# A change to a kernel

A Trainium2 kernel in Tile for eight cores. Each change is traced through the code before it is run; then its result is given, and at the end why.

## The inputs

From the reference program:

~~~python
kernel_name = 'mk_adj_preln_d2_adj_512_576a16'
~~~

The reference program's inputs, by name, type and shape, before any split over the cores:

~~~text
x: bfloat16 [4096, 512]
adj: bfloat16 [4096, 4096]
L0_gnn_Wq: bfloat16 [512, 512]
L0_gnn_bq: bfloat16 [512]
L0_gnn_Wk: bfloat16 [512, 512]
L0_gnn_bk: bfloat16 [512]
L0_gnn_Wv: bfloat16 [512, 512]
L0_gnn_bv: bfloat16 [512]
L1_gnn_weight: bfloat16 [512, 512]
L1_gnn_linear_i: bfloat16 [1, 8, 64]
L1_gnn_linear_j: bfloat16 [1, 8, 64]
~~~

## The kernel

This version passes the check below.

~~~python
import concourse.bass as bass
import concourse.tile as tile
from concourse import mybir
from concourse.libnrt import ArmIdentity, get_dma_mask_from_physical
from concourse.masks import make_identity
BF = mybir.dt.bfloat16
F32 = mybir.dt.float32
U32 = mybir.dt.uint32
I32 = mybir.dt.int32
ACT = mybir.ActivationFunctionType
OP = mybir.AluOpType
AX = mybir.AxisListType
P = 128
NT = 4
NR = 8
FT = 4
D = 512
N = 4096
EPS = 1e-5
NH = 8
HD = 64
NEG = 1e10
HALF_ULP = NEG / 2 ** 26
ND = 2
KG = 5
GROUPS = [list(range(8))]
def input_shard_spec():
    rows = (("core_a", "core_b", "hbm"), None)
    return {"x": rows, "adj": rows}
def kernel(tc: tile.TileContext, ins: dict, outs: list) -> None:
    nc = tc.nc
    x, adj = ins["x"], ins["adj"]
    wq, bq, wk = ins["L0_gnn_Wq"], ins["L0_gnn_bq"], ins["L0_gnn_Wk"]
    wv, bv, wg = ins["L0_gnn_Wv"], ins["L0_gnn_bv"], ins["L1_gnn_weight"]
    li, lj = ins["L1_gnn_linear_i"], ins["L1_gnn_linear_j"]
    out = outs[0]
    half_scale = 0.5 / (D ** 0.5)
    keep = tc.sbuf_pool(name="keep", bufs=1)
    psum = tc.psum_pool(name="psum", bufs=1)
    with keep as kp, psum as ps:
        def mm_ps(name):
            return ps.tile([P, 512], F32, tag="mm", bufs=3, name=name)
        def tp_ps(name):
            return ps.tile([P, 1024], BF, tag="tp", bufs=2, name=name)
        def pv_ps(name):
            return ps.tile([P, 512], F32, tag="pv", bufs=2, name=name)
        def acc_ps(name):
            return ps.tile([P, 512], F32, tag="acc", bufs=1, name=name)
        def chain_tp(name):
            return ps.tile([P, 1024], BF, tag="acc", bufs=1, name=name)
        def transpose_blocks(dst, src_bf, n):
            for k in range(n):
                nc.tensor.transpose(dst[:, k * P:(k + 1) * P], src_bf[:, k * P:(k + 1) * P], ident[:])
        ident = kp.tile([P, P], BF, name="ident")
        eps_pow = kp.tile([P, 2], F32, name="eps_pow")
        adj_sb = [kp.tile([P, N], BF, name=f"adj{t}") for t in range(NT)]
        hT = [kp.tile([P, NR, FT * P], BF, name=f"hT{t}") for t in range(NT)]
        hN = [kp.tile([P, NR, D], BF, name=f"hN{t}") for t in range(NT)]
        dT = [kp.tile([P, 32, P], BF, name=f"dT{t}") for t in range(ND)]
        bv_bc = kp.tile([P, D], BF, name="bv_bc")
        wv_sb = kp.tile([P, FT, D], BF, name="wv_sb")
        wg_sb = kp.tile([P, FT, D], BF, name="wg_sb")
        xr = [kp.tile([P, D], F32, name=f"xr{t}") for t in range(NT)]
        xo = [kp.tile([P, D], BF, name=f"xo{t}") for t in range(NT)]
        qT = kp.tile([P, FT, NT * P], BF, name="qT")
        cnt = kp.tile([P, NT, 4], F32, name="cnt")
        rcnt = kp.tile([P, NT], F32, name="rcnt")
        amax = kp.tile([P, NT], F32, name="amax")
        top = {t: kp.tile([P, 8], F32, name=f"top{t}") for t in range(ND, NT)}
        topw = {t: kp.tile([P, 8], F32, name=f"topw{t}") for t in range(ND, NT)}
        topi = {t: kp.tile([P, 8], U32, name=f"topi{t}") for t in range(ND, NT)}
        tmpi = {t: kp.tile([P, 8], U32, name=f"tmpi{t}") for t in range(ND, NT)}
        diag = {t: kp.tile([P, KG, P], BF, name=f"diag{t}") for t in range(ND, NT)}
        whd = nc.dram_tensor("whd", [NT, NR * P, D], BF)
        li_bc = kp.tile([P, D], BF, name="li_bc")
        lj_bc = kp.tile([P, D], BF, name="lj_bc")
        ones = kp.tile([P, P], BF, name="ones")
        ident_f = kp.tile([P, P], F32, name="ident_f")
        flag = kp.tile([1, 1], I32, name="flag")
        nc.gpsimd.memset(ones[:], 1.0)
        def p_tile(name):
            return kp.tile([P, 1024], BF, tag="p", bufs=5, name=name)
        def pT_tile(name):
            return kp.tile([P, 1024], BF, tag="pT", bufs=4, name=name)
        make_identity(nc, ident[:])
        nc.vector.memset(eps_pow[:], -0.5)
        def layer_norm_relu(pool, src, dst, tag, both):
            st = pool.tile([P, 6], F32, tag="st", bufs=2, name=f"st_{tag}")
            mv = pool.tile([P, 2], F32, tag="mv", bufs=2, name=f"mv_{tag}")
            rs = pool.tile([P, 2], F32, tag="rs", bufs=2, name=f"rs_{tag}")
            nc.vector.bn_stats(st[:], src)
            nc.vector.bn_aggr(mv[:], st[:])
            nc.vector.tensor_scalar_add(rs[:, 0:1], mv[:, 1:2], EPS)
            nc.gpsimd.tensor_tensor(rs[:, 0:1], rs[:, 0:1], eps_pow[:, 0:1], OP.pow)
            nc.vector.scalar_tensor_tensor(rs[:, 1:2], mv[:, 0:1], -1.0, rs[:, 0:1], OP.mult, OP.mult)
            if both:
                lo, hi = slice(0, D // 2), slice(D // 2, D)
                nc.scalar.activation(dst[:, lo], src[:, lo], ACT.Relu, bias=rs[:, 1:2], scale=rs[:, 0:1])
                nc.vector.tensor_scalar(dst[:, hi], src[:, hi], rs[:, 0:1], rs[:, 1:2], OP.mult, OP.add)
                nc.vector.tensor_scalar_max(dst[:, hi], dst[:, hi], 0.0)
            else:
                nc.scalar.activation(dst, src, ACT.Relu, bias=rs[:, 1:2], scale=rs[:, 0:1])
        def share(kind, t, name):
            return kp.tile([P, D], BF, tag=f"{kind}{t}", name=name)
        def hold(inst, until):
            tc.add_manual_dep(inst.ins, until.ins.name, mybir.DependencyInfo(mybir.DependencyClass.Sync, mybir.DependencyReason.DATA), reason="order")
            return inst
        def load_after(ins_, **kw):
            hold(nc.sync.dma_start(**kw), ins_)
        with tc.sbuf_pool(name="early", bufs=1) as ep:
            wq_sb = ep.tile([P, FT, D], BF, name="wq_sb")
            wk_sb = ep.tile([P, FT, D], BF, name="wk_sb")
            wkT = ep.tile([P, FT, D], BF, name="wkT")
            q1 = ep.tile([P, FT, NT * P], BF, name="q1")
            bq_sb = ep.tile([P, FT], BF, name="bq_sb")
            bqf = ep.tile([P, FT], F32, name="bqf")
            ho = [share("sh", t, f"ho{t}") for t in range(NT)]
            hTo = [share("sm", t, f"hTo{t}") for t in range(NT)]
            for t in range(NT):
                nc.sync.dma_start(out=xo[t][:], in_=x[t * P:(t + 1) * P, :])
            nc.sync.dma_start(out=wk_sb[:], in_=wk.rearrange("(a p) d -> p a d", p=P))
            nc.sync.dma_start(out=wq_sb[:], in_=wq.rearrange("(a p) d -> p a d", p=P))
            with nc.allow_non_contiguous_dma(reason="small bias column load"):
                nc.sync.dma_start(out=bq_sb[:], in_=bq[:].rearrange("(a p) -> p a", p=P))
            H = N // 2
            nc.sync.dma_start(out=adj_sb[0][:, :H], in_=adj[0:P, :H])
            warm = acc_ps("warm")
            for _ in range(36):
                nc.tensor.matmul(warm[:, :P], lhsT=ident[:], rhs=ident[:], start=True, stop=True)
            evac = []
            for g in range(2):
                st = ep.tile([P, 2, 6], F32, name=f"st{g}")
                mv = ep.tile([P, 2, 2], F32, name=f"mv{g}")
                rs = ep.tile([P, 2, 2], F32, name=f"rs{g}")
                for k in range(2):
                    nc.vector.bn_stats(st[:, k, :], xo[2 * g + k][:])
                    nc.vector.bn_aggr(mv[:, k, :], st[:, k, :])
                nc.vector.tensor_scalar_add(rs[:, :, 0], mv[:, :, 1], EPS)
                nc.gpsimd.tensor_tensor(rs[:, :, 0], rs[:, :, 0], eps_pow[:], OP.pow)
                nc.vector.scalar_tensor_tensor(rs[:, :, 1], mv[:, :, 0], -1.0, rs[:, :, 0], OP.mult, OP.mult)
                for k in range(2):
                    nc.scalar.activation(ho[2 * g + k][:], xo[2 * g + k][:], ACT.Relu, bias=rs[:, k, 1:2], scale=rs[:, k, 0:1])
            for t in range(NT):
                tp = tp_ps(f"tp_h{t}")
                transpose_blocks(tp, ho[t][:], FT)
                evac.append(nc.vector.tensor_copy(hTo[t][:], tp[:, :FT * P]))
            send = []
            with tc.collective(
                replica_groups=GROUPS,
                shared_outs=[b[:] for b in hT] + [b[:] for b in hN],
                sems=2 * NT,
            ) as cc:
                for t in range(NT):
                    cc.remote_dma_broadcast_einops(hT[t][:], hTo[t][:], remote_sem=cc.sems[t], repeat="R p f -> S p R f")
                for t in range(NT):
                    cc.remote_dma_broadcast_einops(hN[t][:], ho[t][:], remote_sem=cc.sems[NT + t], repeat="R p f -> S p R f")
                send = list(cc.triggers)
                for t in range(NT):
                    cc.wait_inc(cc.sems[t], 16, acquire=[hT[t][:]])
                for t in range(NT):
                    cc.wait_inc(cc.sems[NT + t], 16, acquire=[hN[t][:]])
            load_after(evac[0], out=adj_sb[0][:, H:], in_=adj[0:P, H:])
            load_after(evac[1], out=adj_sb[1][:], in_=adj[P:2 * P, :])
            load_after(send[2], out=adj_sb[2][:], in_=adj[2 * P:3 * P, :])
            load_after(send[3], out=wv_sb[:], in_=wv.rearrange("(a p) d -> p a d", p=P))
            load_after(send[3], out=bv_bc[:], in_=bv[:].unsqueeze(0).to_broadcast([P, D]))
            load_after(send[3], out=wg_sb[:], in_=wg.rearrange("(a p) d -> p a d", p=P))
            load_after(send[3], out=adj_sb[3][:], in_=adj[3 * P:4 * P, :])
            load_after(send[3], out=li_bc[:], in_=li.rearrange("o h k -> o (h k)").to_broadcast([P, D]))
            load_after(send[3], out=lj_bc[:], in_=lj.rearrange("o h k -> o (h k)").to_broadcast([P, D]))
            for dt_ in range(FT):
                tp = tp_ps("tp_w")
                for f in range(FT):
                    nc.tensor.transpose(tp[:, f * P:(f + 1) * P], wk_sb[:, f, dt_ * P:(dt_ + 1) * P], ident[:])
                nc.scalar.copy(wkT[:, dt_, :], tp[:, :D])
            nc.gpsimd.tensor_copy(bqf[:], bq_sb[:])
            HP = 2 * P
            for hb in range(2):
                cols = slice(hb * HP, (hb + 1) * HP)
                for g in range(FT):
                    pm = mm_ps("q1_ps")
                    for k in range(2):
                        for f in range(FT):
                            nc.tensor.matmul(pm[:, k * P:(k + 1) * P], lhsT=wq_sb[:, f, g * P:(g + 1) * P], rhs=hTo[hb * 2 + k][:, f * P:(f + 1) * P], start=f == 0, stop=f == FT - 1)
                    if g % 2:
                        nc.scalar.activation(q1[:, g, cols], pm[:, :HP], ACT.Identity, bias=bqf[:, g:g + 1], scale=1.0)
                    else:
                        nc.vector.tensor_scalar_add(q1[:, g, cols], pm[:, :HP], bqf[:, g:g + 1])
                for g in range(FT):
                    pm = mm_ps("q_ps")
                    for f in range(FT):
                        nc.tensor.matmul(pm[:, :HP], lhsT=wkT[:, f, g * P:(g + 1) * P], rhs=q1[:, f, cols], start=f == 0, stop=f == FT - 1)
                    if g % 2:
                        nc.scalar.mul(qT[:, g, cols], pm[:, :HP], half_scale)
                    else:
                        nc.vector.tensor_scalar_mul(qT[:, g, cols], pm[:, :HP], half_scale)
        for t in range(NT):
            nc.gpsimd.tensor_tensor(xr[t][:], xo[t][:], bv_bc[:], OP.add)
        with tc.sbuf_pool(name="work", bufs=1, reuse_waits="tile") as wp:
            s_tiles = {}
            started = {}
            def scores(it):
                for t in range(NT):
                    s_tiles[it, t] = wp.tile([P, N // 4], F32, tag="s", bufs=8, name="s")
                mx = wp.tile([P, 8], F32, tag="mx", bufs=2, name="mx")
                s_tiles[it, "mx"] = mx
            def score_chunk(it, t, hf):
                s, mx = s_tiles[it, t], s_tiles[it, "mx"]
                pm = mm_ps("s_ps")
                for f in range(FT):
                    nc.tensor.matmul(pm[:], lhsT=qT[:, f, it * P:(it + 1) * P], rhs=hT[t][:, hf * 4:hf * 4 + 4, f * P:(f + 1) * P], start=f == 0, stop=f == FT - 1)
                av = adj_sb[it][:].rearrange("p (r t j) -> p r t j", r=NR, t=NT)[:, hf * 4:hf * 4 + 4, t, :]
                c = t * 2 + hf
                nc.vector.tensor_tensor_reduce(
                    s[:, hf * 512:(hf + 1) * 512].rearrange("p (r j) -> p r j", r=4), pm[:].rearrange("p (r j) -> p r j", r=4), av,
                    scale=2.0, scalar=-3.0e38, op0=OP.add, op1=OP.max, accum_out=mx[:, c:c + 1])
            probs = {}
            def softmax_start(it):
                nm = wp.tile([P, 1], F32, tag="nm", bufs=2, name="nm")
                started[it] = nc.vector.tensor_reduce(nm[:], s_tiles[it, "mx"][:], axis=AX.X, op=OP.max, negate=True)
                den = wp.tile([P, 4], F32, tag="den", bufs=2, name="den")
                probs[it] = den, []
                for t in range(NT):
                    p = p_tile("p")
                    nc.scalar.activation(p[:], s_tiles[it, t][:], ACT.Exp, bias=nm[:], scale=1.0, accum_out=den[:, t:t + 1])
                    probs[it][1].append(p)
            def softmax_pv(it, fill=lambda n: None):
                if it not in probs:
                    softmax_start(it)
                last = it == NT - 1
                den, p_tiles = probs[it]
                dsum = wp.tile([P, 1], F32, tag="dsum", bufs=2, name="dsum")
                pv = pv_ps("pv")
                for t in range(NT):
                    tp = tp_ps("tp_p")
                    transpose_blocks(tp, p_tiles[t][:], NR)
                    pT = pT_tile("pT")
                    (nc.scalar.copy if it >= 2 else nc.vector.tensor_copy)(pT[:], tp[:])
                    for r in range(NR):
                        nc.tensor.matmul(pv[:], lhsT=pT[:, r * P:(r + 1) * P], rhs=hN[t][:, r, :], start=t == 0 and r == 0, stop=t == NT - 1 and r == NR - 1)
                nc.vector.reduce_sum(dsum[:], den[:], axis=AX.X)
                nc.vector.reciprocal(dsum[:], dsum[:])
                ph = share("sm", 0, "ph")
                lo, hi = slice(0, D // 2), slice(D // 2, D)
                if last:
                    nc.scalar.mul(ph[:, lo], pv[:, lo], dsum[:])
                    nc.vector.tensor_scalar_mul(ph[:, hi], pv[:, hi], dsum[:])
                else:
                    nc.scalar.mul(ph[:], pv[:], dsum[:])
                fill(3)
                tp = chain_tp("tp_ph")
                for f in range(FT):
                    nc.tensor.transpose(tp[:, f * P:(f + 1) * P], ph[:, f * P:(f + 1) * P], ident[:])
                phT = share("sm", 1, "phT")
                nc.vector.tensor_copy(phT[:], tp[:, :D])
                fill(1)
                po = acc_ps("po")
                for f in range(FT):
                    nc.tensor.matmul(po[:], lhsT=phT[:, f * P:(f + 1) * P], rhs=wv_sb[:, f, :], start=f == 0, stop=f == FT - 1)
                nc.vector.tensor_tensor(xr[it][:], po[:], xr[it][:], OP.add)
                fill(16)
                h2 = share("sm", 2, "h2")
                layer_norm_relu(wp, xr[it][:], h2[:], f"b{it}", last)
                tp = chain_tp("tp_h2")
                for f in range(FT):
                    nc.tensor.transpose(tp[:, f * P:(f + 1) * P], h2[:, f * P:(f + 1) * P], ident[:])
                h2T = share("sm", 3, "h2T")
                nc.vector.tensor_copy(h2T[:], tp[:, :D])
                fill(3)
                po = acc_ps("wh_ps")
                for f in range(FT):
                    nc.tensor.matmul(po[:], lhsT=h2T[:, f * P:(f + 1) * P], rhs=wg_sb[:, f, :], start=f == 0, stop=f == FT - 1)
                if last:
                    nc.scalar.copy(who[it][:, lo], po[:, lo])
                    nc.vector.tensor_copy(who[it][:, hi], po[:, hi])
                else:
                    nc.scalar.copy(who[it][:], po[:])
            who = [share("sh", t, f"who{t}") for t in range(NT)]
            def mask_tile(name):
                return kp.tile([P, 1024], BF, tag="fb", bufs=2, name=name)
            def top_mask(t, after):
                m1 = mask_tile("m1")
                hold(nc.vector.tensor_tensor(m1[:], adj_sb[t][:, :1024], adj_sb[t][:, 1024:2048], OP.max), after)
                nc.vector.tensor_tensor(m1[:], m1[:], adj_sb[t][:, 2048:3072], OP.max)
                nc.vector.tensor_tensor(m1[:], m1[:], adj_sb[t][:, 3072:], OP.max)
                nc.vector.reduce_max(amax[:, t:t + 1], m1[:], axis=AX.X)
                for b in range(4):
                    dm = mask_tile("dm")
                    nc.vector.tensor_scalar(dm[:], adj_sb[t][:, b * 1024:(b + 1) * 1024], amax[:, t:t + 1], 0.0, OP.is_ge, OP.add, accum_out=cnt[:, t, b:b + 1])
                    tp = ps.tile([P, 1024], BF, tag="mm", bufs=3, name="tp_d")
                    transpose_blocks(tp, dm[:], 8)
                    nc.scalar.copy(dT[t][:, b * 8:(b + 1) * 8, :], tp[:].rearrange("p (k i) -> p k i", k=8))
                nc.vector.reduce_sum(rcnt[:, t:t + 1], cnt[:, t, :], axis=AX.X)
                nc.vector.reciprocal(rcnt[:, t:t + 1], rcnt[:, t:t + 1])
            def top_index(t, after):
                W = N // 4
                cv = wp.tile([P, 32], F32, tag="cand_v", bufs=1, name="cand_v")
                ci = wp.tile([P, 32], U32, tag="cand_i", bufs=1, name="cand_i")
                cf = wp.tile([P, 32], F32, tag="cand_f", bufs=1, name="cand_f")
                for b in range(4):
                    c8, seg = slice(b * 8, b * 8 + 8), adj_sb[t][:, b * W:(b + 1) * W]
                    hold(nc.vector.max(cv[:, c8], seg), after)
                    nc.vector.max_index(ci[:, c8], cv[:, c8], seg)
                    nc.vector.tensor_scalar_add(cf[:, c8], ci[:, c8], float(b * W + 1))
                nc.vector.reduce_max(amax[:, t:t + 1], cv[:], axis=AX.X)
                nc.vector.scalar_tensor_tensor(cf[:], cv[:], amax[:, t:t + 1], cf[:], OP.is_ge, OP.mult)
                nc.vector.max(top[t][:], cf[:])
                nc.vector.tensor_scalar(topw[t][:], top[t][:], 0.5, 0.0, OP.is_ge, OP.add, accum_out=cnt[:, t, 0:1])
                nc.vector.reciprocal(rcnt[:, t:t + 1], cnt[:, t, 0:1])
                nc.vector.tensor_scalar(topi[t][:], top[t][:], 1.0, 0.0, OP.subtract, OP.max)
                j, u = topi[t][:], tmpi[t][:]
                b = kp.tile([P, 8], U32, tag="idx_b", bufs=2, name="idx_b")[:]
                nc.vector.tensor_scalar(b, j, 9, 7, OP.logical_shift_right, OP.logical_shift_left)
                nc.vector.tensor_scalar(u, j, 7, 3, OP.logical_shift_right, OP.bitwise_and)
                nc.vector.tensor_single_scalar(u, u, 10, OP.logical_shift_left)
                nc.vector.tensor_tensor(u, u, b, OP.bitwise_or)
                nc.vector.tensor_single_scalar(j, j, 127, OP.bitwise_and)
                nc.vector.tensor_tensor(j, j, u, OP.bitwise_or)
                for k in range(KG):
                    nc.scalar.mul(diag[t][:, k, :], ident[:], topw[t][:, k:k + 1])
            def prod_tile(name):
                return kp.tile([P, D], F32, tag="fb", bufs=2, name=name)
            def head_dots(dst, src, vec, after=None):
                pr = prod_tile("pr")
                mul = nc.gpsimd.tensor_tensor(pr[:], src, vec, OP.mult)
                if after is not None:
                    hold(mul, after)
                nc.vector.reduce_sum(dst, pr[:].rearrange("p (h k) -> p h k", h=NH), axis=AX.X)
            def head_norms(after):
                c = wp.tile([P, FT, 2, NH], F32, name="c_heads")
                for f in range(FT):
                    for n, vec in enumerate((li_bc, lj_bc)):
                        head_dots(c[:, f, n, :], wg_sb[:, f, :], vec[:], after)
                return c
            def logit_bound(c):
                csq = wp.tile([P, FT, 2 * NH], BF, name="c_sq")
                n16 = wp.tile([P, 2, NH], F32, name="n16")
                n2 = wp.tile([P, 2], F32, name="n2")
                lim = wp.tile([P, 1], F32, name="lim")
                cv = c[:].rearrange("p f n h -> p f (n h)")
                nc.vector.tensor_tensor(csq[:], cv, cv, OP.mult)
                pn = ps.tile([P, 512], F32, tag="tp", bufs=2, name="norm_ps")
                nc.tensor.matmul(pn[:, :FT * 2 * NH], lhsT=ones[:], rhs=csq[:].rearrange("p f h -> p (f h)"), start=True, stop=True)
                nc.vector.reduce_sum(n16[:].rearrange("p n h -> p (n h)"), pn[:, :FT * 2 * NH].rearrange("p (f h) -> p h f", f=FT), axis=AX.X)
                nc.vector.reduce_max(n2[:], n16[:], axis=AX.X)
                nc.vector.reduce_sum(lim[:], n2[:], axis=AX.X)
                nc.vector.tensor_scalar_mul(lim[:], lim[:], 2.0 * D * 1.04)
                return lim
            def count_unsafe(lim):
                d = wp.tile([P, NT], F32, name="dist")
                bad = wp.tile([P, NT], F32, name="bad")
                low = wp.tile([P, NT], F32, name="low")
                tot = wp.tile([P, 1], F32, name="tot")
                totb = wp.tile([P, 1], BF, name="totb")
                nc.vector.tensor_scalar(d[:], amax[:], 1.0, HALF_ULP, OP.subtract, OP.mult)
                nc.vector.tensor_tensor(d[:], d[:], d[:], OP.mult)
                nc.vector.tensor_scalar(bad[:], d[:], lim[:], None, OP.is_le)
                nc.vector.tensor_scalar(low[:], amax[:], 2.0 ** -8, None, OP.is_lt)
                nc.vector.tensor_tensor(bad[:], bad[:], low[:], OP.max)
                for t in range(ND, NT):
                    nc.vector.tensor_tensor(bad[:, t:t + 1], bad[:, t:t + 1], topw[t][:, KG:KG + 1], OP.max)
                nc.vector.reduce_sum(tot[:], bad[:], axis=AX.X)
                nc.vector.tensor_copy(totb[:], tot[:])
                pn = ps.tile([P, 512], F32, tag="tp", bufs=2, name="flag_ps")
                nc.tensor.matmul(pn[0:1, 0:1], lhsT=totb[:], rhs=ones[:, 0:1], start=True, stop=True)
                nc.vector.tensor_copy(flag[:], pn[0:1, 0:1])
            def full_attention():
                nc.vector.tensor_copy(ident_f[:], ident[:])
                adj_rows = [hN[t][:].rearrange("p r f -> p (r f)") for t in range(NT)]
                for t in range(NT):
                    nc.sync.dma_start(out=adj_rows[t], in_=adj[t * P:(t + 1) * P, :])
                ajc = wp.tile([P, NT, NR, NH], F32, name="ajc")
                aic = wp.tile([P, NT, NH], F32, name="aic")
                for t in range(NT):
                    head_dots(aic[:, t, :], who[t][:], li_bc[:])
                    for r in range(NR):
                        head_dots(ajc[:, t, r, :], whg[t][:, r, :], lj_bc[:])
                row = [wp.tile([P, 1024], F32, tag="s", bufs=8, name="aj_row") for _ in range(NT)]
                s = [wp.tile([P, 1024], F32, tag="s", bufs=8, name="s_full") for _ in range(NT)]
                for h in range(NH):
                    hs = slice(h * HD, (h + 1) * HD)
                    for t in range(NT):
                        for hf in range(2):
                            z = acc_ps("row_ps")
                            for r in range(4):
                                nc.tensor.matmul(z[:, r * P:(r + 1) * P], lhsT=ajc[:, t, hf * 4 + r, h:h + 1].to_broadcast([P, P]), rhs=ident_f[:], start=True, stop=True)
                            nc.scalar.copy(row[t][:, hf * 512:(hf + 1) * 512], z[:])
                    for it in range(NT):
                        mx = wp.tile([P, 8], F32, tag="mx", bufs=2, name="mx_full")
                        nm = wp.tile([P, 1], F32, tag="nm", bufs=2, name="nm_full")
                        den = wp.tile([P, 4], F32, tag="den", bufs=2, name="den_full")
                        dsum = wp.tile([P, 1], F32, tag="dsum", bufs=2, name="dsum_full")
                        for t in range(NT):
                            av = adj_rows[it].rearrange("p (r t j) -> p t r j", r=NR, t=NT)[:, t, :, :]
                            nc.vector.tensor_scalar(s[t][:].rearrange("p (r j) -> p r j", r=NR), av, 1.0, NEG, OP.subtract, OP.mult)
                            for hf in range(2):
                                half = slice(hf * 512, (hf + 1) * 512)
                                z = prod_tile("logit")
                                nc.vector.tensor_scalar_add(z[:], row[t][:, half], aic[:, it, h:h + 1])
                                lr = z
                                nc.vector.scalar_tensor_tensor(lr[:], z[:], 0.2, z[:], OP.mult, OP.max)
                                nc.vector.tensor_tensor(s[t][:, half], s[t][:, half], lr[:], OP.add)
                                nc.vector.reduce_max(mx[:, t * 2 + hf:t * 2 + hf + 1], s[t][:, half], axis=AX.X)
                        nc.vector.tensor_reduce(nm[:], mx[:], axis=AX.X, op=OP.max, negate=True)
                        pv = pv_ps("pv_full")
                        for t in range(NT):
                            p = p_tile("p_full")
                            nc.scalar.activation(p[:], s[t][:], ACT.Exp, bias=nm[:], scale=1.0, accum_out=den[:, t:t + 1])
                            tp = tp_ps("tp_full")
                            transpose_blocks(tp, p[:], NR)
                            pT = pT_tile("pT_full")
                            nc.vector.tensor_copy(pT[:], tp[:])
                            for r in range(NR):
                                nc.tensor.matmul(pv[:, :HD], lhsT=pT[:, r * P:(r + 1) * P], rhs=whg[t][:, r, hs], start=t == 0 and r == 0, stop=t == NT - 1 and r == NR - 1)
                        nc.vector.reduce_sum(dsum[:], den[:], axis=AX.X)
                        nc.vector.reciprocal(dsum[:], dsum[:])
                        nc.vector.scalar_tensor_tensor(xr[it][:, hs], pv[:, :HD], dsum[:], xr[it][:, hs], OP.mult, OP.add)
                nc.vector.memset(rcnt[:], 0.0)
            def score_rows(it):
                scores(it)
                for t in range(NT):
                    for hf in range(2):
                        score_chunk(it, t, hf)
            scores(0)
            scores(1)
            for t in range(NT):
                for it in range(2):
                    for hf in range(2):
                        score_chunk(it, t, hf)
            softmax_pv(0)
            score_rows(2)
            top_mask(0, started[0])
            softmax_pv(1)
            score_rows(3)
            top_mask(1, started[1])
            heads = head_norms(started[1])
            softmax_pv(2)
            whg = [adj_sb[t][:].rearrange("p (r f) -> p r f", r=NR) for t in range(NT)]
            def gather_wh(ts):
                with tc.collective(replica_groups=GROUPS, shared_outs=[whd[t] for t in ts] + [adj_sb[t][:] for t in ts], sems=2 * len(ts)) as cc:
                    for n, t in enumerate(ts):
                        cc.remote_dma_broadcast_einops(whd[t].rearrange("(r p) f -> p r f", r=NR), who[t][:], remote_sem=cc.sems[len(ts) + n], repeat="R p f -> S p R f")
                        cc.remote_dma_broadcast_einops(whg[t], who[t][:], remote_sem=cc.sems[n], repeat="R p f -> S p R f")
                    for n, t in enumerate(ts):
                        cc.wait_inc(cc.sems[n], 16, acquire=[adj_sb[t][:]])
                    for n, t in enumerate(ts):
                        cc.wait_inc(cc.sems[len(ts) + n], 16, acquire=[whd[t]])
            acc = [mm_ps(f"acc{i}") for i in range(3)] + [pv_ps("acc3")]
            def agg_steps(it, ts):
                for t in ts:
                    for r in range(NR):
                        nc.tensor.matmul(acc[it][:], lhsT=dT[it][:, r * 4 + t, :], rhs=whg[t][:, r, :], start=t == 0 and r == 0, stop=t == 3 and r == NR - 1)
                        yield
            def agg(it, ts):
                for _ in agg_steps(it, ts):
                    pass
            gather_wh((0, 1))
            softmax_start(3)
            top_index(2, started[3])
            gather_wh((2,))
            early = (s for ts in ((0, 1), (2,)) for it in range(ND) for s in agg_steps(it, ts))
            def fill(n):
                for _ in range(n):
                    next(early, None)
            softmax_pv(3, fill)
            top_index(3, started[3])
            count_unsafe(logit_bound(heads))
            oo = [share("sh", t, f"oo{t}") for t in range(NT)]
            def finish(it):
                done[it] = nc.vector.scalar_tensor_tensor(oo[it][:], acc[it][:], rcnt[:, it:it + 1], xr[it][:], OP.mult, OP.add)
            gat = {}
            for it, slot in ((2, p_tile), (3, pT_tile)):
                two = [slot(f"gat{it}") for _ in range((KG + 1) // 2)]
                gat[it] = [two[k // 2][:, (k % 2) * D:(k % 2 + 1) * D] for k in range(KG)]
            def gather_rows(it, ks, after=None):
                for k in ks:
                    g = nc.gpsimd.indirect_dma_start(
                        out=gat[it][k], out_offset=None, in_=whd[:, :, :].rearrange("t j f -> (t j) f"),
                        in_offset=bass.IndirectOffsetOnAxis(ap=topi[it][:, k:k + 1], axis=0))
                    if after is not None:
                        hold(g, after)
            def pick(it):
                for k in range(KG):
                    nc.tensor.matmul(acc[it][:], lhsT=diag[it][:, k, :], rhs=gat[it][k], start=k == 0, stop=k == KG - 1)
                finish(it)
            og = hT
            ov = out.rearrange("(r t p) f -> t p r f", r=NR, t=NT)
            arms = [ArmIdentity(k, n=128) for k in range(128)]
            def route(arm):
                rank = arm.logical % NR
                chip = arm.logical - rank
                mates = [a for a in arms if chip <= a.logical < chip + NR]
                root = [a for a in mates if a.logical == chip][0]
                masks = {int(a): get_dma_mask_from_physical(int(a), int(root)) for a in mates}
                return rank, root.pa, masks[int(arm)], sum(m.bit_count() for a, m in masks.items() if a != int(root))
            done = {}
            with tc.collective(replica_groups=GROUPS, shared_outs=[whd[3], adj_sb[3][:]] + [b[:] for b in og], sems=NT + 2) as cc:
                cc.remote_dma_broadcast_einops(whd[3].rearrange("(r p) f -> p r f", r=NR), who[3][:], remote_sem=cc.sems[NT], repeat="R p f -> S p R f")
                cc.remote_dma_broadcast_einops(whg[3], who[3][:], remote_sem=cc.sems[NT + 1], repeat="R p f -> S p R f")
                cc.wait_inc(cc.sems[NT], 16, acquire=[whd[3]])
                cc.wait_inc(cc.sems[NT + 1], 16, acquire=[adj_sb[3][:]])
                for _ in early:
                    pass
                unsafe = nc.values_load(flag[0:1, 0:1], min_val=0, max_val=P * NT)
                with tc.If(unsafe > 0):
                    full_attention()
                for _ in early:
                    pass
                gather_rows(2, range(KG))
                agg(0, (3,))
                finish(0)
                agg(1, (3,))
                finish(1)
                pick(2)
                def send(arm, ts):
                    rank, root, mask, _ = route(arm)
                    for t in ts:
                        if rank == 0:
                            nc.scalar.copy(og[t][:, 0, :], oo[t][:])
                            continue
                        cc.remote_dma(og[t][:, rank, :], oo[t][:], remote_sem=cc.sems[t], pid=root.pnc, routing_id=root.rid, dma_engine_mask=mask)
                def send_only(t):
                    for arm in tc.SwitchCoreId([mybir.EngineType.Pool, mybir.EngineType.Activation], n=128):
                        send(arm, (t,))
                gather_rows(3, (0,))
                send_only(0)
                gather_rows(3, (1, 2), done[0])
                send_only(1)
                gather_rows(3, (3,), done[1])
                send_only(2)
                gather_rows(3, (4,), done[2])
                pick(3)
                for arm in tc.SwitchCoreId([mybir.EngineType.Pool, mybir.EngineType.Activation, mybir.EngineType.SP], n=128):
                    send(arm, (3,))
                    rank, _, _, total = route(arm)
                    if rank == 0:
                        for t in range(NT):
                            cc.wait_inc(cc.sems[t], total, acquire=[og[t][:]])
                        for t in range(NT):
                            nc.sync.dma_start(out=ov[t], in_=og[t][:])
~~~

## The check

Each version is built for the chip and then run in the instruction-level simulator with its race detector on. The run must end, and the outputs must be finite and agree with the reference within bounds. A version can fail by a data race, a semaphore race, a deadlock, NaN or inf, wrong values, a read of memory that it has not written, or a refusal by the build. The simulator fills memory that was never written with NaN and refuses most reads of bytes that still belong to an earlier tile. Tile gives a tile its slot at its first write; tiles of one tag take their slots in the order in which the code first writes them, while other ready work may be reordered; a deadlock over slots is found when the kernel is built.

## Change 1, to the kernel above

~~~diff
--- before.py
+++ after.py
@@ -90,8 +90,11 @@
             rs = pool.tile([P, 2], F32, tag="rs", bufs=2, name=f"rs_{tag}")
             nc.vector.bn_stats(st[:], src)
             nc.vector.bn_aggr(mv[:], st[:])
-            nc.vector.tensor_scalar_add(rs[:, 0:1], mv[:, 1:2], EPS)
-            nc.gpsimd.tensor_tensor(rs[:, 0:1], rs[:, 0:1], eps_pow[:, 0:1], OP.pow)
+            if both:
+                nc.gpsimd.tensor_scalar(rs[:, 0:1], mv[:, 1:2], EPS, -0.5, OP.add, OP.pow)
+            else:
+                nc.vector.tensor_scalar_add(rs[:, 0:1], mv[:, 1:2], EPS)
+                nc.gpsimd.tensor_tensor(rs[:, 0:1], rs[:, 0:1], eps_pow[:, 0:1], OP.pow)
             nc.vector.scalar_tensor_tensor(rs[:, 1:2], mv[:, 0:1], -1.0, rs[:, 0:1], OP.mult, OP.mult)
             if both:
                 lo, hi = slice(0, D // 2), slice(D // 2, D)
@@ -125,8 +128,10 @@
             H = N // 2
             nc.sync.dma_start(out=adj_sb[0][:, :H], in_=adj[0:P, :H])
             warm = acc_ps("warm")
-            for _ in range(36):
-                nc.tensor.matmul(warm[:, :P], lhsT=ident[:], rhs=ident[:], start=True, stop=True)
+            def keep_warm(n):
+                for _ in range(n):
+                    nc.tensor.matmul(warm[:, :P], lhsT=ident[:], rhs=ident[:], start=True, stop=True)
+            keep_warm(48)
             evac = []
             for g in range(2):
                 st = ep.tile([P, 2, 6], F32, name=f"st{g}")
@@ -144,6 +149,8 @@
                 tp = tp_ps(f"tp_h{t}")
                 transpose_blocks(tp, ho[t][:], FT)
                 evac.append(nc.vector.tensor_copy(hTo[t][:], tp[:, :FT * P]))
+                if t < 2:
+                    keep_warm(6)
             send = []
             with tc.collective(
                 replica_groups=GROUPS,
@@ -215,6 +222,7 @@
                     s[:, hf * 512:(hf + 1) * 512].rearrange("p (r j) -> p r j", r=4), pm[:].rearrange("p (r j) -> p r j", r=4), av,
                     scale=2.0, scalar=-3.0e38, op0=OP.add, op1=OP.max, accum_out=mx[:, c:c + 1])
             probs = {}
+            sent = []
             def softmax_start(it):
                 nm = wp.tile([P, 1], F32, tag="nm", bufs=2, name="nm")
                 started[it] = nc.vector.tensor_reduce(nm[:], s_tiles[it, "mx"][:], axis=AX.X, op=OP.max, negate=True)
@@ -238,6 +246,8 @@
                     (nc.scalar.copy if it >= 2 else nc.vector.tensor_copy)(pT[:], tp[:])
                     for r in range(NR):
                         nc.tensor.matmul(pv[:], lhsT=pT[:, r * P:(r + 1) * P], rhs=hN[t][:, r, :], start=t == 0 and r == 0, stop=t == NT - 1 and r == NR - 1)
+                if not last:
+                    softmax_start(it + 1)
                 nc.vector.reduce_sum(dsum[:], den[:], axis=AX.X)
                 nc.vector.reciprocal(dsum[:], dsum[:])
                 ph = share("sm", 0, "ph")
@@ -272,7 +282,7 @@
                     nc.tensor.matmul(po[:], lhsT=h2T[:, f * P:(f + 1) * P], rhs=wg_sb[:, f, :], start=f == 0, stop=f == FT - 1)
                 if last:
                     nc.scalar.copy(who[it][:, lo], po[:, lo])
-                    nc.vector.tensor_copy(who[it][:, hi], po[:, hi])
+                    sent.append(nc.vector.tensor_copy(who[it][:, hi], po[:, hi]))
                 else:
                     nc.scalar.copy(who[it][:], po[:])
             who = [share("sh", t, f"who{t}") for t in range(NT)]
@@ -359,7 +369,7 @@
                 nc.vector.tensor_tensor(bad[:], bad[:], low[:], OP.max)
                 for t in range(ND, NT):
                     nc.vector.tensor_tensor(bad[:, t:t + 1], bad[:, t:t + 1], topw[t][:, KG:KG + 1], OP.max)
-                nc.vector.reduce_sum(tot[:], bad[:], axis=AX.X)
+                hold(nc.vector.reduce_sum(tot[:], bad[:], axis=AX.X), sent[0])
                 nc.vector.tensor_copy(totb[:], tot[:])
                 pn = ps.tile([P, 512], F32, tag="tp", bufs=2, name="flag_ps")
                 nc.tensor.matmul(pn[0:1, 0:1], lhsT=totb[:], rhs=ones[:, 0:1], start=True, stop=True)
@@ -432,8 +442,8 @@
             top_mask(0, started[0])
             softmax_pv(1)
             score_rows(3)
-            top_mask(1, started[1])
-            heads = head_norms(started[1])
+            top_mask(1, started[2])
+            heads = head_norms(started[2])
             softmax_pv(2)
             whg = [adj_sb[t][:].rearrange("p (r f) -> p r f", r=NR) for t in range(NT)]
             def gather_wh(ts):
@@ -455,7 +465,6 @@
                 for _ in agg_steps(it, ts):
                     pass
             gather_wh((0, 1))
-            softmax_start(3)
             top_index(2, started[3])
             gather_wh((2,))
             early = (s for ts in ((0, 1), (2,)) for it in range(ND) for s in agg_steps(it, ts))
~~~

### Trace

Step 1, the hunks in order.
(a) `layer_norm_relu`: with `both`, one `nc.gpsimd.tensor_scalar` from `mv[:, 1:2]` to `rs[:, 0:1]` replaces the vector add and the pow `tensor_tensor`.
(b) `keep_warm(n)` wraps the warm matmuls on `warm` (PSUM tag "acc", bufs=1); 48 replaces 36.
(c) `keep_warm(6)` follows the transposes for t = 0 and 1.
(d) A list `sent` is created.
(e) `softmax_start(it + 1)` runs inside `softmax_pv(it)` after the pv matmuls when not last; tags nm, den (bufs 2), p (bufs 5), s (8), mx (2).
(f) `sent` receives the vector copy into `who[3]`.
(g) `reduce_sum(tot)` is held on `sent[0]`.
(h) `top_mask(1)` and `head_norms` are held on `started[2]`.
(i) The separate `softmax_start(3)` is removed.

Step 2, hunk (a). The call is `nc.gpsimd.tensor_scalar(rs[:, 0:1], mv[:, 1:2], EPS, -0.5, OP.add, OP.pow)`. The argument order matches `nc.vector.tensor_scalar(dst, src, s1, s2, op0, op1)` elsewhere, so it gives (var + 1e-5)^(-0.5), the same value as the old pair. Shapes are [128, 1] in and out, both F32 in SBUF, so the rule that GpSimd has no PSUM access is not met. `mv` is written by `bn_aggr` on the vector engine, a tile dependency that Tile orders across engines. `rs[:, 0:1]` is read next by `scalar_tensor_tensor`, after this write.
Is pow legal as the second op of a GpSimd `tensor_scalar`? The passing lines show pow on GpSimd only as `tensor_tensor`. The Trainium skill does not say which ops this form takes. This remains a small build risk rather than a found fault.

Step 3, hunks (b) and (c). `warm` takes the single "acc" slot at its first matmul. Its last access is now the `keep_warm(6)` after t = 1. The next tile of tag "acc" is `tp_ph` in `softmax_pv(0)`, far later in code, so its slot waits on earlier work only. The matmuls read `ident`, written by `make_identity`. Every one has start=True and columns 0:128, and nothing reads `warm`. The tp tiles sit in other slots, hence other banks, and both writers are the tensor engine. The count comes to 48 + 12 and no constant depends on it. `evac` still receives four entries, so `evac[0]` and `evac[1]` are unchanged.

Step 4, hunk (e): does each `softmax_start` find its scores written?
it = 0: `scores(0)`, `scores(1)` and all 16 chunks for rows 0 and 1 come first. `softmax_pv(0)` starts 0 itself, then starts 1 after its pv matmuls.
it = 1: `score_rows(2)` stands before `softmax_pv(1)`. There `1 in probs` holds, so 1 is not restarted, and 2 is started with `s_tiles[2, *]` and its mx written in all eight columns (c = t*2+hf, 0..7).
it = 2: `score_rows(3)` stands before `softmax_pv(2)`, which starts 3.
it = 3: `last` is true and 4 is never asked for. `probs[3]` exists, so the removed call (i) leaves no gap, and no row is started twice.

Step 5: can a tag ring deadlock, or a live tile lose its slot? For each tag, it is enough here that the tile `bufs` positions earlier has all its accesses earlier in code than the new tile's first write.
- p, bufs 5: row 0 takes slots 0..3; row 1's first tile takes slot 4, and the next three wait for row 0's tiles. The transposes of all four row 0 tiles are written in the t loop before `softmax_start(1)`, so they precede. Rows 2 and 3 follow the same pattern.
- den, bufs 2: den(1) is first written while den(0) is still to be read by `reduce_sum(dsum, den)`. Two slots hold both. den(2) is first written in `softmax_pv(1)`, after den(0)'s sum in `softmax_pv(0)`. den(3) needs den(1), summed in `softmax_pv(1)`, and is written in `softmax_pv(2)`. The local `den, p_tiles = probs[it]` is bound before the new start, so row it's sum reads its own tile.
- nm, bufs 2: nm(2) needs the Exps of row 0, which are earlier.
- mx, bufs 2: mx(2) needs `started[0]`; mx(3) in `score_rows(3)` needs `started[1]`, now in `softmax_pv(0)`, earlier.
- s, bufs 8: row 2 needs row 0's Exps, row 3 needs row 1's. Both precede.
All waits point backward in code, so the ring order closes without a cycle.

Step 6: later users of these slots. `gat2` takes three tiles of tag p, first written by `gather_rows(2, ...)` after the If. Row 3's p tiles end in `softmax_pv(3)`, before that. In `full_attention`, `p_full` and "s" tiles come after rows 2 and 3 are consumed; row 3's Exps are now only earlier. The first writes of "mm" tiles keep their order, since `softmax_start` touches no PSUM.

Step 7, hunk (h). `hold(inst, until)` makes the later instruction wait on the earlier. `started[2]` is set in `softmax_pv(1)`; `top_mask(1, started[2])` is called two statements later, so the key exists. `started[2]` needs only row 2's scores, which do not need `top_mask(1)` or the "fb" tiles. `top_mask(1)` uses "fb" (bufs 2) in code order behind `top_mask(0)`, held on `started[0]`, earlier again. Its PSUM "mm" tiles follow row 3's score tiles, which wait on row 1's s slots, already released by earlier Exps. Does the later hold let `adj_sb[1]` be overwritten before `top_mask(1)` reads it? `gather_wh((0, 1))` lists `adj_sb[t][:]` in `shared_outs` and is written after those reads, so the tile history orders them locally; the collective's signal to its peers is not among the printed lines.

Step 8, hunk (i). `top_index(2, started[3])` now names an instruction from `softmax_pv(2)`, set before the call, and `top_index(3, started[3])` likewise. Row 3's scores read `adj_sb[3]` and row 2's `adj_sb[2]`; both remain ahead of the gathers into those tiles.

Step 9, hunks (d), (f), (g). `sent` is a list made in the enclosing scope before any call; append needs no rebinding. It receives one entry, in `softmax_pv(3)`, before `count_unsafe(logit_bound(heads))` is called, so `sent[0]` is valid. The vector copy to `who[3][:, hi]` depends on `wh_ps`, which does not depend on `tot`. `flag` follows `tot`, and `values_load` follows `flag`. The edge goes from later to earlier on one in-order queue: no cycle, no value changed. The name `send`, later reused as a function, is distinct from `sent`.

Step 10, weighing. No race, no unwritten read and no cycle was found. Arithmetic matches the old form. The riskiest new access is den(1), written while den(0) is still unread; `den = wp.tile([P, 4], F32, tag="den", bufs=2, name="den")` closes it. The remaining doubt is pow in the GpSimd `tensor_scalar`, a possible refusal by the build. The forecast is that the version passes.

Verdict before the run: it passes the check (chance of passing: 87 in 100).

### Result

The version was refused by the build.

~~~text
AssertionError: tensor_scalar on nc.gpsimd: op0=add and op1=pow must each be one of bypass, add, subtract, mult, max, min, is_equal, is_gt, is_ge, is_le, is_lt, the Pool engine's TENSOR_SCALAR op set (neuron-cc: NCC_IXCG966 "Instruction engine check failed (Pool)"; a bit-vector op pair is a Vector-engine-only form there, NCC_IBIR766). not_equal and the bit-vector ops run on nc.vector.tensor_scalar; divide, pow, mod and abs_max on neither engine's tensor_scalar
~~~

## Trying a fix

Step 2 of the trace named this doubt and left it as a small build risk. The message settles it: `op1=pow` is outside the listed Pool set for `nc.gpsimd.tensor_scalar`, while `op0=add` is inside, and the vector form takes no pow either. The repair needs pow through the `tensor_tensor` form.

~~~diff
--- before.py
+++ after.py
@@ -92,5 +92,6 @@
             nc.vector.bn_aggr(mv[:], st[:])
             if both:
-                nc.gpsimd.tensor_scalar(rs[:, 0:1], mv[:, 1:2], EPS, -0.5, OP.add, OP.pow)
+                nc.gpsimd.tensor_scalar(rs[:, 0:1], mv[:, 1:2], EPS, 0.0, OP.add, OP.add)
+                nc.gpsimd.tensor_tensor(rs[:, 0:1], rs[:, 0:1], eps_pow[:, 0:1], OP.pow)
             else:
                 nc.vector.tensor_scalar_add(rs[:, 0:1], mv[:, 1:2], EPS)
~~~

The Pool `tensor_scalar` now uses `OP.add` twice, both in the listed set, and adds `EPS` and then 0.0. The pow is the `tensor_tensor` form that `early` already builds, with -0.5 from `eps_pow`. Both Pool instructions cover the same 128 partitions, so each Q7 core reads its own results. The chain stays on GpSimd, as the change intended. The build stopped before the other hunks were tested, so a hidden slot or ordering fault is the main risk. Chance of passing: 85 in 100.

The patched version passed the check.

The run confirms that the message's fault is gone and that the patched version as a whole passes; it was not run on a chip, and no hunk was tested alone. The patch cures the fault for the check. It gives up the fused call, with two Pool instructions in place of one, but keeps the vector add out of the `both` branch. The add could also stay on `nc.vector`, as the `else` branch has it.

## Why change 1 failed

The rule comes from the message: each op of a Pool `tensor_scalar` must stand in that form's own set. Before the change, `layer_norm_relu` kept within it: the add was a vector `tensor_scalar_add`, and the power was a Pool `tensor_tensor` with its exponent in `eps_pow`. Since `both` is `last`, only row 3, in `softmax_pv(3, fill)`, issued the refused form.

On a chip. The build refuses this version, so no program exists and nothing reaches a chip.

The trace in hindsight. Step 2 reached the right line and asked the right question, whether pow is legal as the second op of a GpSimd `tensor_scalar`. It noted that the kernel shows pow on GpSimd only as `tensor_tensor`, then left the matter as "a small build risk rather than a found fault", and Step 10 forecast a pass. That gave too little weight to the difference between two instruction forms.

The printed code gave the hint: every `pow` in the passing kernel reads its exponent from `eps_pow`, a tile filled with -0.5, and a separate vector add comes first, although one fused call would be shorter. That hints at the limit without proving it; the op list itself appears in the message.

Step 3's count of 48 + 12, Step 4's start order and Step 5's slot counts agree with the code, and the patched version keeps those changes. Step 9's claim that the `tot` edge runs along the vector queue also holds.

To carry over. When a change fuses two instructions into one `tensor_scalar` on `nc.gpsimd`, check each op against that instruction form's own op set; `pow` in a GpSimd `tensor_tensor` does not make it legal there, and by the message `nc.vector.tensor_scalar` does not take it either.
